# A change to a kernel

A Trainium2 kernel in raw Bass. Each change is traced through the code before it is run; then its result is given, and at the end why.

## The inputs

From the reference program:

~~~python
kernel_name = 'mk_conv_seq_d2_conv_nhwc192_r4_908793'
~~~

The reference program's inputs, by name, type and shape:

~~~text
x: float32 [32, 56, 56, 48]
L0_conv_W1: float32 [16, 48]
L0_conv_b1: float32 [16]
L0_conv_W2: float32 [16, 16]
L0_conv_b2: float32 [16]
L0_conv_mask_token: float32 [8, 16]
L0_conv_Wh: float32 [2304, 16]
L0_conv_bh: float32 [2304]
L0_conv_Wd: float32 [16, 48]
L0_conv_bd: float32 [16]
L0_conv_Wu: float32 [48, 16]
L0_conv_bu: float32 [48]
L1_conv_ln1_g: float32 [48]
L1_conv_ln1_b: float32 [48]
L1_conv_w_qkv: float32 [48, 144]
L1_conv_b_qkv: float32 [144]
L1_conv_bias_table: float32 [169, 6]
L1_conv_w_proj: float32 [48, 48]
L1_conv_b_proj: float32 [48]
L1_conv_ln2_g: float32 [48]
L1_conv_ln2_b: float32 [48]
L1_conv_w_ffn1: float32 [3, 3, 48, 192]
L1_conv_bn1_scale: float32 [192]
L1_conv_bn1_shift: float32 [192]
L1_conv_w_ffn2: float32 [1, 1, 192, 48]
L1_conv_bn2_scale: float32 [48]
L1_conv_bn2_shift: float32 [48]
~~~

## The kernel

This version passes the check below. Parts that the changes do not touch are left out, as marked.

~~~python
from contextlib import ExitStack
import numpy as np
import concourse.bass as bass
from concourse import mybir
F32 = mybir.dt.float32
F32R = mybir.dt.float32r
ALU = mybir.AluOpType
ACT = mybir.ActivationFunctionType
AX = mybir.AxisListType
B, H, W, C = 32, 56, 56, 48
D, M = 16, 8
WS, SHIFT, HEADS = 7, 3, 6
HD = C // HEADS
HID = 4 * C
HA, HB = 128, HID - 128
N = WS * WS
NWC = W // WS
# ... lines 18 to 30 left out
BO = 64
PP = BO + C
T2 = WS * W
RC = H // WS
CHUNKS = RC * B // 2
QP = BO + N
VW = 2 * HD + 2
HN = HEADS * N
DUOS = NWC // 2
YW = W + 2
TY = WS * YW
# ... lines 42 to 63 left out
PACK2 = Pack({
    "wq": (PP, PP), "wk": (PP, PP), "wv": (PP, 2 * C), "wvd": (PP, PP), "wp": (PP, PP),
    "g1": (PP, 1), "be1": (PP, 1), "bq": (PP, 1), "bk": (PP, 1), "bv": (PP, 1), "bp": (PP, 1),
    "g2": (PP, 1), "be2": (PP, 1), "rel": (QP, HN), "masked": (QP, 4 * N),
    "center": (PP, PP), "sum": (PP, PP), "head": (PP, HEADS), "eps": (PP, 1),
    "couple": (2 * N, 2), "own": (2 * N, 2 * HD), "ident": (QP, QP), "pick": (QP, 2 * N),
# ... lines 70 to 74 left out
def layer0(nc, x, pack, x1s):
    ctx = ExitStack()
    with ctx:
        def sb(name, shape, dtype=F32):
            return ctx.enter_context(nc.sbuf_tensor(name, shape, dtype))
        def sem(name):
            return ctx.enter_context(nc.semaphore(name))
# ... lines 82 to 104 left out
        ps = [ctx.enter_context(nc.psum_tensor(f"pa{i}", [128, 512], F32)) for i in range(8)]
# ... lines 106 to 120 left out
        def w(name):
            return PACK1.at(cw, name)
# ... lines 123 to 126 left out
        block = ctx.enter_context(nc.Block())
        @block.sync
        def _(sp):
# ... lines 130 to 134 left out
            def store(k, g):
                wrap = SHIFT * W
                for start, end, chunks in ((0, 3, 3), (3, 5, 5), (5, RC - 1, C1)):
                    sp.wait_ge(x1_done, (g * C1 + chunks) * PAIRS + 1)
                    for p in range(PAIRS):
                        pair = g * PAIRS + p
                        sp.dma_start(x1s[start:end, pair, :, :].rearrange("n c t -> c n t"),
                                     xt[k][:, p, wrap + start * T2:wrap + end * T2].rearrange(
                                         "c (n t) -> c n t", n=end - start)).then_inc(x_out[k], 16)
                        if start == 0:
                            sp.dma_start(x1s[RC - 1, pair, :, T2 - wrap:T2], xt[k][:, p, 0:wrap]).then_inc(x_out[k], 16)
                        if end == RC - 1:
                            sp.dma_start(x1s[RC - 1, pair, :, 0:T2 - wrap], xt[k][:, p, wrap + end * T2:HW]).then_inc(x_out[k], 16)
# ... lines 148 to 173 left out
        def _(pe):
            pe.wait_ge(weights_in, 16)
            pe.wait_ge(wu_set, 1)
            with pe.Fori(0, GROUPS // 2) as gg:
                for k in range(2):
                    g = gg * 2 + k
                    pe.wait_ge(x_in[k], gg * (PAIRS * 16) + PAIRS * 16)
                    for c in range(C1 + 2):
                        if c == FIRST:
                            pe.wait_ge(x_rest_in[k], gg * (PAIRS * 16) + PAIRS * 16)
                        if c < C1:
                            if c == 1:
                                pe.wait_ge(x1_done, g * (C1 * PAIRS) + 1)
                            for p in range(PAIRS):
                                if c >= 2 and p % 2 == 0:
                                    pe.wait_ge(relu_done, (g * C1 + c - 2) * 2 + p // 2 + 1)
                                mm = pe.matmul(ps[2 * (c % 2) + p // 2][64 * (p % 2):64 * (p % 2) + 64, 0:T1],
                                               w("w1d"), xt[k][:, p, cols(c)], start=True, stop=True)
                                if p % 2 == 1:
                                    mm.then_inc(in_mm, 1)
# ... lines 194 to 220 left out
                    for c in range(C1 + 1):
                        if c < C1:
                            if c >= 2:
                                pe.wait_ge(gelu_done, g * C1 + c - 1)
                            for i, (weights, image) in enumerate(((cwt_hi, down_hi), (cwt_hi, down_lo), (cwt_lo, down_hi))):
                                if c == 0 and i == 2:
                                    pe.wait_ge(cwt_set, g + 1)
                                for t in range(TAPS):
                                    mm = pe.matmul(ps[c % 2][:, 0:T1], weights[:, t, :, :].rearrange("q i c -> q (i c)"),
                                                   image[:, c * R1 + t // 3:c * R1 + t // 3 + R1, t % 3:t % 3 + W],
                                                   start=i == 0 and t == 0, stop=i == 2 and t == TAPS - 1)
                            mm.then_inc(conv_done, 1)
                        if c >= 1:
                            pe.wait_ge(conv_split, g * C1 + c)
                            for p in range(PAIRS):
# ... lines 236 to 238 left out
                                for i, (weights, image) in enumerate(((wu_hi, conv_hi), (wu_lo, conv_hi), (wu_hi, conv_lo))):
                                    mm = pe.matmul(ps[2 + p][0:P1, 0:T1], weights[:, rows], image[:, (c - 1) % 2, :],
                                                   start=i == 0, stop=i == 2)
                                mm.then_inc(up_done, 1)
        @block.scalar
        def _(act):
            act.wait_ge(weights_in, 16)
            act.wait_ge(pad_zero, 1)
            with act.Fori(0, GROUPS // 2) as gg:
                for k in range(2):
                    g = gg * 2 + k
                    for c in range(C1 + 1):
                        if c < C1:
                            if c >= 2:
                                act.wait_ge(down_split, g * C1 + c - 1)
                            for q in range(2):
                                act.wait_ge(in_mm, (g * C1 + c) * 2 + q + 1)
                                for i in range(2):
                                    rows = slice(64 * q + 32 * i, 64 * q + 32 * i + 32)
                                    ins = act.activation(mid[rows, c % 2, :], ps[2 * (c % 2) + q][64 * i + 32:64 * i + 64, 0:T1],
                                                         ACT.Gelu_apprx_sigmoid, bias=w("bd")[rows, :])
                                ins.then_inc(down_done, 1)
                            act.wait_ge(down_done, (g * C1 + c) * 2 + 2)
                            act.activation(down_hi[:, 1 + c * R1:1 + (c + 1) * R1, 1:1 + W],
                                           mid[:, c % 2, :].rearrange("q (r n) -> q r n", r=R1), ACT.Copy).then_inc(down_hi_set, 1)
                        if c >= 1:
                            act.wait_ge(w2_done, g * C1 + c)
                            act.activation(feat[:, cols(c - 1)], ps[4 + (c - 1) % 2][:, 0:T1], ACT.Identity,
                                           bias=w("b2")).then_inc(feat_done, 1)
                    act.wait_ge(nmax_done, g + 1)
                    act.activation(mask[:, :], mask[:, :], ACT.Exp, bias=nmax[:, :],
                                   accum_out=lsum[:, :]).then_inc(exp_done, 1)
                    for c in range(C1):
# ... lines 272 to 276 left out
                        act.activation(conv_hi[:, c % 2, :], mid[:, c % 2, :], ACT.Copy).then_inc(conv_hi_set, 1)
        @block.vector
        def _(dve):
# ... lines 280 to 284 left out
            with dve.Fori(0, GROUPS // 2) as gg:
                for k in range(2):
                    g = gg * 2 + k
                    for c in range(C1 + 2):
                        if c < C1:
                            if c >= 2:
                                dve.wait_ge(w2_done, g * C1 + c - 1)
                            for q in range(2):
                                dve.wait_ge(down_done, (g * C1 + c) * 2 + q + 1)
                                for i in range(2):
                                    rows = slice(64 * q + 32 * i, 64 * q + 32 * i + 32)
                                    ins = dve.tensor_scalar(hidden[rows, c % 2, :], ps[2 * (c % 2) + q][64 * i:64 * i + 32, 0:T1],
                                                            w("b1")[rows, :], 0.0, op0=ALU.add, op1=ALU.max)
                                ins.then_inc(relu_done, 1)
# ... lines 299 to 311 left out
                    for c in range(C1):
# ... lines 313 to 315 left out
                        dve.tensor_tensor_reduce(out=hidden[:, c % 2, :], in0=ps[6 + c % 2][:, 0:T1], in1=feat[:, cols(c)],
                                                 scale=1.0, scalar=0.0, op0=ALU.mult, op1=ALU.add,
# ... lines 318 to 323 left out
                    for s in range(2):
                        dve.tensor_tensor(mrep[:, s, :, :], ps[4][:, 0:GI].unsqueeze(2).to_broadcast([128, GI, D]),
                                          ci[:, s, :].unsqueeze(1).to_broadcast([128, GI, D]),
# ... lines 327 to 333 left out
                    for i in range(GI):
                        ins = dve.tensor_scalar(cwt_hi[:, :, i, :], cw_hi[:, :, :], image[:, i:i + 1], None, op0=ALU.mult)
                    ins.then_inc(cwt_hi_set, 1)
                    dve.wait_ge(cw_lo_set, g + 1)
                    for i in range(GI):
                        ins = dve.tensor_scalar(cwt_lo[:, :, i, :], cw_lo[:, :, :], image[:, i:i + 1], None, op0=ALU.mult)
                    ins.then_inc(cwt_set, 1)
                    for c in range(C1):
                        for p in range(PAIRS):
                            dve.wait_ge(up_done, (g * C1 + c) * PAIRS + p + 1)
                            dve.scalar_tensor_tensor(out=xt[k][:, p, cols(c)], in0=ps[2 + p][0:P1, 0:T1],
                                                     scalar=w("bu"), in1=xt[k][:, p, cols(c)],
                                                     op0=ALU.add, op1=ALU.add).then_inc(x1_done, 1)
def attention(nc, x1s, pack, x2s, ys):
    ctx = ExitStack()
    with ctx:
        def sb(name, shape, dtype=F32):
            return ctx.enter_context(nc.sbuf_tensor(name, shape, dtype))
        def sem(name):
            return ctx.enter_context(nc.semaphore(name))
        cw = sb("cw2", [128, PACK2.width])
        wqs, wks, wvs = sb("wqs", [PP, PP]), sb("wks", [PP, PP]), sb("wvs", [PP, 2 * C])
        bqs, bks, bvs, bps = sb("bqs", [PP, 1]), sb("bks", [PP, 1]), sb("bvs", [PP, 1]), sb("bps", [PP, 1])
        bias = sb("bias", [QP, 2, 2, HN])
        xin = [sb(f"xin{a}", [PP, WS, XP]) for a in range(2)]
        xres = [sb(f"xres{a}", [PP, WS, W]) for a in range(2)]
        xc = sb("xc", [PP, T2])
        sum_r = sb("sum_r", [PP, PP], F32R)
        sq = sb("sq", [PP, T2])
        sq_hi, sq_lo = sb("sq_hi", [PP, T2], F32R), sb("sq_lo", [PP, T2], F32R)
        sq2_hi, sq2_lo = sb("sq2_hi", [PP, T2], F32R), sb("sq2_lo", [PP, T2], F32R)
        lnv = sb("lnv", [PP, T2])
        rstd = sb("rstd", [PP, T2])
        h = sb("h", [PP, NWC, 2, N])
        ks = sb("ks", [PP, NWC, N])
        q = [sb(f"q{a}", [PP, NWC, N]) for a in range(2)]
        kex = [sb(f"kex{a}", [PP, NWC, HEADS, N]) for a in range(2)]
        vs = [sb(f"vs{a}", [2 * N, NWC * 2 * (HEADS // 2), VW]) for a in range(2)]
        s_sb = [sb(f"s{i}", [QP, 2, HN]) for i in range(2)]
        mx = [sb(f"mx{i}", [QP, 2, HEADS]) for i in range(2)]
        pt = [sb(f"pt{d}", [2 * N, 2, HEADS // 2, 2, N]) for d in range(DUOS)]
        rden = [sb(f"rden{half}", [QP, 4 * HEADS]) for half in range(2)]
        on = [sb(f"on{a}", [QP, NWC, C]) for a in range(2)]
        ot = sb("ot", [PP, WS, W])
# ... lines 378 to 387 stand in the diff
            sem("folded"), sem("bias_mm"), sem("biases"), sem("bp_mm"), sem("tables"), sem("pad_set"))
        sum_set = sem("sum_set")
        sq_split, sq2_split = sem("sq_split"), sem("sq2_split")
        x_in = [sem(f"at_x_in{a}") for a in range(2)]
        x2_out = [sem(f"x2_out{a}") for a in range(2)]
        y_out = [sem(f"y_out{a}") for a in range(2)]
        xres_in = [sem(f"xres_in{a}") for a in range(2)]
        wrapped = sem("wrapped")
        center_mm, xc_copied, squared, var_mm, ln_done, rstd_done, h_done, h_twice = (
            sem("center_mm"), sem("xc_copied"), sem("squared"), sem("var_mm"), sem("ln_done"), sem("rstd_done"), sem("h_done"),
            sem("h_twice"))
        q_mm, q_set, k_mm, k_set, v_mm, v_set, kex_set = (
            sem("q_mm"), sem("q_set"), sem("k_mm"), sem("k_set"), sem("v_mm"), sem("v_set"), sem("kex_set"))
        rden_set, o_set, ot_mm, ot_set, proj_mm, x2_set = (
            sem("rden_set"), sem("o_set"), sem("ot_mm"), sem("ot_set"), sem("proj_mm"), sem("x2_set"))
        center2_mm, xc2_copied, squared2, var2_mm, ln2_done, rstd2_done, ymul_done, y_set = (
            sem("center2_mm"), sem("xc2_copied"), sem("squared2"), sem("var2_mm"), sem("ln2_done"), sem("rstd2_done"),
            sem("ymul_done"), sem("y_set"))
        s_mm, s_biased, max_done, shifted, pool_shifted, exp_done, t_mm, pt_set, pv_mm = (
            sem("s_mm"), sem("s_biased"), sem("max_done"), sem("shifted"), sem("pool_shifted"), sem("exp_done"), sem("t_mm"),
            sem("pt_set"), sem("pv_mm"))
        def w(name):
            return PACK2.at(cw, name)
        pairs = B // 2
        def each_chunk(body):
# ... lines 413 to 416 left out
            for low, start, end in ((0, 1, split), (1, split, last)):
                with body.engine.Fori(start, end) as m:
                    body(m * 2, m, 0, low)
                    body(m * 2 + 1, m, 1, low)
            body(CHUNKS - 2, last, 0, 1)
            body(CHUNKS - 1, last, 1, 1)
        def at_edges(n):
            if isinstance(n, int):
                return n >= 2, n >= 1, n + 1 < CHUNKS, n + 2 < CHUNKS
            return True, True, True, True
        def by_head(tile):
            return tile[:, :, :].rearrange("q i (h k) -> q (i h) k", h=HEADS)
        def windows(ap):
            return ap.rearrange("c (r w k) -> c w r k", r=WS, w=NWC)
        block = ctx.enter_context(nc.Block())
        @block.sync
        def _(sp):
            sp.dma_start(cw[:, :], pack).then_inc(weights_in, 16)
            def load(n, a):
                for i in range(2):
                    sp.dma_start(xin[a][BO * i:BO * i + C, :, 0:W],
                                 x1s[n, C * i:C * i + C, :].rearrange("c (r n) -> c r n", r=WS)).then_inc(x_in[a], 16)
            def store(n, a):
                sp.wait_ge(x2_set, n + 1)
                sp.wait_ge(y_set, n + 1)
                for i in range(2):
                    sp.dma_start(x2s[n, C * i:C * i + C, :].rearrange("c (r n) -> c r n", r=WS),
                                 xo[a][BO * i:BO * i + C, :, :]).then_inc(x2_out[a], 16)
                    sp.dma_start(ys[n, C * i:C * i + C, :].rearrange("c (r n) -> c r n", r=WS),
                                 y[a][BO * i:BO * i + C, :, :]).then_inc(y_out[a], 16)
# ... lines 447 to 449 left out
            def load_residual(n, a):
                if at_edges(n)[0]:
                    sp.wait_ge(x2_set, n - 1)
                for i in range(2):
                    sp.dma_start(xres[a][BO * i:BO * i + C, :, :],
                                 x1s[n, C * i:C * i + C, :].rearrange("c (r n) -> c r n", r=WS)).then_inc(xres_in[a], 16)
# ... lines 456 to 477 left out
        def _(pool):
            for a in range(2):
                ins = pool.memset(xin[a][:, :, :], 0.0)
            ins.then_inc(xin_zeroed, 1)
            for a in range(2):
                pool.memset(xres[a][:, :, :], 0.0)
                ins = pool.memset(y[a][:, :, :], 0.0)
            ins.then_inc(zeroed, 1)
            pool.wait_ge(weights_in, 16)
            for a in range(2):
                ins = pool.tensor_copy(vs[a][:, :, 2 * HD:VW],
                                       w("couple").unsqueeze(1).to_broadcast([2 * N, NWC * 2 * (HEADS // 2), 2]))
            ins.then_inc(vones_set, 1)
# ... lines 491 to 493 left out
            def split_squares2(n):
                pool.wait_ge(squared2, n + 1)
                pool.tensor_tensor(sq2_lo[:, :], sq2[:, :], sq2_hi[:, :], ALU.subtract).then_inc(sq2_split, 1)
            def before_twice(n):
                pool.wait_ge(h_done, n + 1)
                if at_edges(n)[1]:
# ... lines 500 to 502 left out
            def shift(n):
                pool.wait_ge(max_done, n * DUOS + 2)
                pool.tensor_tensor(by_head(s_sb[1]), by_head(s_sb[1]),
                                   mx[1][:, :, :].rearrange("q i h -> q (i h)").unsqueeze(2).to_broadcast([QP, 2 * HEADS, N]),
                                   ALU.subtract).then_inc(pool_shifted, 1)
            def keys(n, a):
                pool.wait_ge(k_set, n + 1)
                if at_edges(n)[0]:
                    pool.wait_ge(s_mm, n * DUOS - DUOS)
                for win in range(NWC):
                    ins = pool.tensor_tensor(kex[a][:, win, :, :],
                                             ks[:, win, :].unsqueeze(1).to_broadcast([PP, HEADS, N]),
                                             w("head").unsqueeze(2).to_broadcast([PP, HEADS, N]), ALU.mult)
                    if win % 2 == 1:
                        ins.then_inc(kex_set, 1)
            def normalize2(n, m, a):
                pool.wait_ge(rstd2_done, n + 1)
                if at_edges(n)[0]:
                    pool.wait_ge(y_out[a], m * 32)
                pool.tensor_tensor(y[a][:, :, 1:1 + W], xc2[:, :].rearrange("c (r n) -> c r n", r=WS),
                                   rstd2[:, :].rearrange("c (r n) -> c r n", r=WS), ALU.mult).then_inc(ymul_done, 1)
            def body(n, m, a, low):
                before2, before, after, after2 = at_edges(n)
# ... lines 526 to 531 left out
                    before_twice(n + 1)
                if before2:
                    normalize2(n - 2, m - 1, a)
                if after:
                    twice()
                    keys(n + 1, 1 - a)
            split_squares(0)
            before_twice(0)
            twice()
            keys(0, 0)
            body.engine = pool
            each_chunk(body)
            last = CHUNKS // 2 - 1
            split_squares2(CHUNKS - 2)
            normalize2(CHUNKS - 2, last, 0)
            split_squares2(CHUNKS - 1)
            normalize2(CHUNKS - 1, last, 1)
        @block.tensor
        def _(pe):
            pe.wait_ge(weights_in, 16)
            for i, name in enumerate(("wq", "wk", "wvd")):
                mm = pe.matmul(ps_m[0][0:PP, i:i + 1], w(name), w("be1"), start=True, stop=True)
            mm.then_inc(bias_mm, 1)
            pe.wait_ge(biases, 3)
# ... lines 556 to 563 stand in the diff
                pe.wait_ge(kex_set, n * DUOS + d + 1)
                if not isinstance(n, int) or n * DUOS + d >= 1:
                    pe.wait_ge(s_biased, n * DUOS + d)
                pe.nop(nofuse=True)
# ... lines 568 to 574 stand in the diff
                t = n * DUOS + d
                pe.wait_ge(exp_done, t + 1)
                if not isinstance(n, int) or t >= 1:
                    pe.wait_ge(pt_set, t)
                for i in range(2):
                    for j in range(HEADS // 2):
                        part = slice(j * 2 * N, (j + 1) * 2 * N)
                        mm = pe.transpose(ps_t[0:2 * N, i, j * 2 * BO:j * 2 * BO + QP], s_sb[d % 2][:, i, part], w("ident"))
                mm.then_inc(t_mm, 1)
            def values(n, half, a):
                pe.wait_ge(pt_set, n * DUOS + 2 * half + 2)
                if half == 0:
                    pe.wait_ge(v_set, n * 2 + 2)
                if not isinstance(n, int) or n * 2 + half >= 1:
                    pe.wait_ge(o_set, n * 2 + half)
                for i in range(4):
                    win = 4 * half + i
                    for j in range(HEADS // 2):
                        for img in range(2):
                            block = (win * 2 + img) * (HEADS // 2) + j
                            mm = pe.matmul(ps_o[BO * img:BO * img + N, (i * (HEADS // 2) + j) * VW:(i * (HEADS // 2) + j + 1) * VW],
                                           pt[win // 2][:, img, j, win % 2, :], vs[a][:, block, :], start=True, stop=True)
# ... lines 597 to 607 stand in the diff
                pe.matmul(ps_m[bank][0:PP, 0:T2], lhs, rhs, start=True, stop=True).then_inc(signal, 1)
            def sum_squares(bank, hi, lo, signal):
                pe.matmul(ps_m[bank][0:PP, 0:T2], sum_r[:, :], hi[:, :], start=True, stop=False)
                pe.matmul(ps_m[bank][0:PP, 0:T2], sum_r[:, :], lo[:, :], start=False, stop=True).then_inc(signal, 1)
            def center(n, a):
                pe.wait_ge(wrapped, n + 1)
                misc(0, w("center"), xin[a][:, :, SHIFT:XP], center_mm)
            def variance(n):
                pe.wait_ge(sq_split, n + 1)
                sum_squares(0, sq_hi, sq_lo, var_mm)
            def queries(n):
                pe.wait_ge(h_done, n + 1)
                misc(1, wqs[:, :], h[:, :, 0, :], q_mm)
            def keys(n):
                misc(0, wks[:, :], h[:, :, 0, :], k_mm)
            def value_rows(n, half):
                if half == 0:
                    pe.wait_ge(h_twice, n + 1)
                    pe.wait_ge(q_set, n + 1)
                else:
                    pe.wait_ge(k_set, n + 1)
                for i in range(4):
                    win = 4 * half + i
                    mm = pe.matmul(ps_m[1 - half][0:2 * N, i * 2 * C:(i + 1) * 2 * C],
                                   h[:, win, :, :].rearrange("c i k -> c (i k)"), wvs[:, :], start=True, stop=True)
# ... lines 633 to 645 stand in the diff
                pe.wait_ge(v_set, n * 2 + 2)
                if after:
                    center(n + 1, 1 - a)
                if before:
                    transposes(n - 1, 3)
                if before2:
                    center2(n - 2, a)
                scores(n, 1, a)
                if before:
                    values(n - 1, 1, 1 - a)
                if after:
                    variance(n + 1)
                transposes(n, 0)
# ... lines 659 to 665 stand in the diff
                transposes(n, 1)
                scores(n, 3, a)
                if after:
                    keys(n + 1)
                    value_rows(n + 1, 0)
                values(n, 0, a)
                if before:
                    outputs(n - 1, 1 - a)
                if after:
                    value_rows(n + 1, 1)
                transposes(n, 2)
                if before:
                    project(n - 1)
            pe.wait_ge(biases, 4)
            pe.wait_ge(sum_set, 1)
            pe.wait_ge(o_rows_set, 1)
            center(0, 0)
            variance(0)
            queries(0)
            pe.wait_ge(ln_done, 1)
            keys(0)
            pe.wait_ge(vones_set, 1)
            value_rows(0, 0)
            value_rows(0, 1)
            body.engine = pe
            each_chunk(body)
            n = CHUNKS - 1
            center2(n - 1, 0)
# ... lines 694 to 700 stand in the diff
            variance2(n)
        @block.scalar
        def _(act):
            act.preload_act_table_set("natural_log_exp_and_others")
            def wrap(n, m, a):
                act.wait_ge(x_in[a], m * 32 + 32)
                act.activation(xin[a][:, :, W:XP], xin[a][:, :, 0:SHIFT], ACT.Copy).then_inc(wrapped, 1)
            def centered(n):
                act.wait_ge(center_mm, n + 1)
                if at_edges(n)[1]:
                    act.wait_ge(h_done, n)
                act.activation(xc[:, :], ps_m[0][0:PP, 0:T2], ACT.Copy).then_inc(xc_copied, 1)
            def squares():
                act.activation(sq[:, :], ps_m[0][0:PP, 0:T2], ACT.Square)
                act.activation(sq_hi[:, :], ps_m[0][0:PP, 0:T2], ACT.Square).then_inc(squared, 1)
            def ln(n):
                act.wait_ge(var_mm, n + 1)
                act.activation(lnv[:, :], ps_m[0][0:PP, 0:T2], ACT.Ln, bias=w("eps"), scale=1 / C).then_inc(ln_done, 1)
            def rsqrt(n):
                act.wait_ge(ln_done, n + 1)
                act.activation(rstd[:, :], lnv[:, :], ACT.Exp, scale=-0.5).then_inc(rstd_done, 1)
            def queries(n, a):
                act.wait_ge(q_mm, n + 1)
                if at_edges(n)[0]:
                    act.wait_ge(s_mm, n * DUOS - DUOS)
                act.activation(q[a][:, :, :], ps_m[1][0:PP, 0:T2].rearrange("c (w k) -> c w k", w=NWC),
                               ACT.Identity, bias=bqs[:, :]).then_inc(q_set, 1)
            def keys(n):
                act.wait_ge(k_mm, n + 1)
                if at_edges(n)[1]:
                    act.wait_ge(kex_set, n * DUOS)
                act.activation(ks[:, :, :], ps_m[0][0:PP, 0:T2].rearrange("c (w k) -> c w k", w=NWC),
                               ACT.Identity, bias=bks[:, :]).then_inc(k_set, 1)
            def outputs(n):
                act.wait_ge(ot_mm, n + 1)
# ... lines 736 to 742 stand in the diff
                else:
                    act.wait_ge(shifted, n * (DUOS - 1) + (1, 0, 2, 3)[d])
                act.activation(s_sb[d % 2][:, :, :], s_sb[d % 2][:, :, :], ACT.Exp).then_inc(exp_done, 1)
            def transposed(n, d):
                t = n * DUOS + d
                act.wait_ge(t_mm, t + 1)
                if at_edges(n)[1]:
                    act.wait_ge(pv_mm, n * 2 + d // 2 - 1)
                act.activation(pt[d][:, :, :, :, :].rearrange("q i j u n -> q i (j u) n"),
                               ps_t[0:2 * N, :, 0:HEADS * BO].rearrange("q i (g n) -> q i g n", n=BO)[:, :, :, 0:N],
                               ACT.Copy).then_inc(pt_set, 1)
            def centered2(n):
# ... lines 755 to 766 stand in the diff
                    act.wait_ge(ymul_done, n)
                act.activation(rstd2[:, :], lnv2[:, :], ACT.Exp, scale=-0.5).then_inc(rstd2_done, 1)
            def y_affine(n, a):
                act.wait_ge(ymul_done, n + 1)
                act.activation(y[a][:, :, 1:1 + W], y[a][:, :, 1:1 + W], ACT.Identity, bias=w("be2"),
                               scale=w("g2")).then_inc(y_set, 1)
            def body(n, m, a, low):
                before2, before, after, after2 = at_edges(n)
                if before:
                    transposed(n - 1, 2)
                    exps(n - 1, 3)
                if after:
                    centered(n + 1)
                if before:
                    transposed(n - 1, 3)
                if after:
                    squares()
                exps(n, 0)
                if before2:
                    centered2(n - 2)
                if after:
                    ln(n + 1)
                transposed(n, 0)
# ... lines 790 to 809 left out
            act.wait_ge(zeroed, 1)
            act.wait_ge(xin_zeroed, 1)
            wrap(0, 0, 0)
            wrap(1, 0, 1)
            centered(0)
            squares()
            ln(0)
            rsqrt(0)
            queries(0, 0)
            keys(0)
            body.engine = act
            each_chunk(body)
            n = CHUNKS - 1
            transposed(n, 2)
            exps(n, 3)
            centered2(n - 1)
            transposed(n, 3)
            ln2(n - 1)
            rsqrt2(n - 1)
            outputs(n)
            y_affine(n - 1, 0)
            centered2(n)
            ln2(n)
            rsqrt2(n)
# ... lines 834 to 841 stand in the diff
            dve.tensor_scalar(wqs[:, :], w("wq"), w("g1"), SCALE, op0=ALU.mult, op1=ALU.mult).then_inc(folded, 1)
            dve.tensor_scalar(wks[:, :], w("wk"), w("g1"), None, op0=ALU.mult).then_inc(folded, 1)
            dve.tensor_scalar(wvs[:, :], w("wv"), w("g1"), None, op0=ALU.mult).then_inc(folded, 1)
            masked = w("masked").rearrange("q (s k) -> q s k", s=4)
            for s in range(4):
                dve.tensor_tensor(bias[:, s // 2, s % 2, :].rearrange("q (h k) -> q h k", h=HEADS),
                                  w("rel").rearrange("q (h k) -> q h k", h=HEADS),
                                  masked[:, s, :].unsqueeze(1).to_broadcast([QP, HEADS, N]), ALU.add).then_inc(tables, 1)
            dve.wait_ge(bias_mm, 1)
            dve.tensor_scalar(bqs[:, :], ps_m[0][0:PP, 0:1], w("bq"), SCALE, op0=ALU.add, op1=ALU.mult).then_inc(biases, 1)
            dve.tensor_scalar(bks[:, :], ps_m[0][0:PP, 1:2], w("bk"), None, op0=ALU.add).then_inc(biases, 1)
            dve.tensor_scalar(bvs[:, :], ps_m[0][0:PP, 2:3], w("bv"), None, op0=ALU.add).then_inc(biases, 1)
            dve.wait_ge(bp_mm, 1)
            dve.tensor_scalar(bps[:, :], ps_m[0][0:PP, 3:4], w("bp"), None, op0=ALU.add).then_inc(biases, 1)
            dve.wait_ge(biases, 4)
            dve.wait_ge(tables, 4)
            dve.wait_ge(zeroed, 1)
            dve.engine_nop().then_inc(pad_set, 1)
# ... lines 860 to 873 stand in the diff
                s4 = by_head(s_sb[i])
                dve.wait_ge(s_biased, t + 1)
                mxi = mx[i][:, :, :].rearrange("q i h -> q (i h)")
                if d == 3:
                    dve.wait_ge(pool_shifted, n + 1)
                dve.tensor_reduce(mxi, s4, AX.X, ALU.max).then_inc(max_done, 1)
                if d == 1:
                    return
                dve.wait_ge(max_done, t + 1)
                dve.tensor_tensor(s4, s4, mxi.unsqueeze(2).to_broadcast([QP, 2 * HEADS, N]),
                                  ALU.subtract).then_inc(shifted, 1)
            def normalize(n):
                dve.wait_ge(rstd_done, n + 1)
                if at_edges(n)[1]:
                    dve.wait_ge(v_mm, n * 2)
                dve.tensor_tensor(h[:, :, 0, :].rearrange("c w (r k) -> c w r k", r=WS), windows(xc[:, :]), windows(rstd[:, :]),
                                  ALU.mult).then_inc(h_done, 1)
            def outputs(n, half, a):
                part = ps_o[0:QP, 0:4 * (HEADS // 2) * VW].rearrange("q (g v) -> q g v", v=VW)
                dve.wait_ge(pv_mm, n * 2 + half + 1)
                if at_edges(n)[1]:
                    dve.wait_ge(o_set, n * 2 + half - 1)
                dve.reciprocal(rden[half][:, :].rearrange("q (g i) -> q g i", i=2), part[:, :, 2 * HD:VW]).then_inc(rden_set, 1)
                dve.wait_ge(rden_set, n * 2 + half + 1)
                if half == 0 and at_edges(n)[0]:
                    dve.wait_ge(ot_mm, n - 1)
                dve.tensor_tensor(on[a][:, 4 * half:4 * half + 4, :].rearrange("q w (j i d) -> q (w j) i d", j=HEADS // 2, i=2),
                                  part[:, :, 0:2 * HD].rearrange("q g (i d) -> q g i d", i=2),
                                  rden[half][:, :].rearrange("q (g i) -> q g i", i=2).unsqueeze(3).to_broadcast(
                                      [QP, 4 * (HEADS // 2), 2, HD]), ALU.mult).then_inc(o_set, 1)
            def residual(n, m, a):
                dve.wait_ge(proj_mm, n + 1)
# ... lines 906 to 912 stand in the diff
                dve.scalar_tensor_tensor(out=xo[a][:, :, 0:SHIFT], in0=rolled[:, :, cut:W], scalar=bps[:, 0:1],
                                         in1=xres[a][:, :, 0:SHIFT], op0=ALU.add, op1=ALU.add).then_inc(x2_set, 1)
            def value_rows(n, half, a):
                dve.wait_ge(v_mm, n * 2 + half + 1)
                if half == 0 and at_edges(n)[0]:
                    dve.wait_ge(pv_mm, n * 2 - 2)
                blocks = 4 * 2 * (HEADS // 2)
                dve.tensor_tensor(vs[a][:, half * blocks:(half + 1) * blocks, 0:2 * HD],
                                  ps_m[1 - half][0:2 * N, 0:4 * 2 * C].rearrange("q (g c) -> q g c", g=blocks),
                                  w("own").unsqueeze(1).to_broadcast([2 * N, blocks, 2 * HD]), ALU.mult).then_inc(v_set, 1)
            def body(n, m, a, low):
                before2, before, after, _ = at_edges(n)
                for d in range(2):
                    add_tables(n, d, low)
                    shift(n, d)
                if before:
                    outputs(n - 1, 1, 1 - a)
                if after:
                    normalize(n + 1)
                add_tables(n, 2, low)
                shift(n, 2)
                add_tables(n, 3, low)
                if after:
# ... lines 936 to 951 left out
def feed_forward(nc, x2s, ys, pack, out):
    ctx = ExitStack()
    with ctx:
        def sb(name, shape, dtype=F32):
            return ctx.enter_context(nc.sbuf_tensor(name, shape, dtype))
        def sem(name):
            return ctx.enter_context(nc.semaphore(name))
# ... lines 959 to 966 left out
        yb = [sb(f"yb{a}", [BO, H * YW]) for a in range(2)]
# ... lines 968 to 974 left out
        ps_a = [ctx.enter_context(nc.psum_tensor(f"ps_a{i}", [128, 512], F32)) for i in range(4)]
        ps_b = [ctx.enter_context(nc.psum_tensor(f"ps_b{i}", [128, 512], F32)) for i in range(2)]
        ps_f = [ctx.enter_context(nc.psum_tensor(f"ps_f{i}", [128, 512], F32)) for i in range(2)]
# ... lines 978 to 989 left out
        def w(name):
            return PACK3.at(cw, name)
        def started(t, n):
            return not isinstance(t, int) or t >= n
# ... lines 994 to 1000 left out
        block = ctx.enter_context(nc.Block())
        @block.sync
        def _(sp):
            sp.dma_start(cw[:, :], pack).then_inc(weights_in, 16)
            def load_rows(pair, a, tile, first, channels, shift, move, signal):
                count = channels.stop - channels.start
                src = ys[:, pair, a * C + channels.start:a * C + channels.stop, :]
                mid = (RC - 1) * WS
# ... lines 1009 to 1011 left out
                low = H - SHIFT - mid - (1 if shift == 0 else 0)
                to += mid * YW
                sp.dma_start(tile[first:first + count, to:to + low * YW], src[RC - 1, :, 0:low * YW]).then_inc(signal, 16)
# ... lines 1015 to 1026 left out
            def load_x(pair, a):
                src = x2s[:, pair, a * C:(a + 1) * C, :]
                mid, edge = (RC - 1) * T2, SHIFT * W
                sp.dma_start(xr[a][:, edge:edge + mid].rearrange("c (n t) -> c n t", n=RC - 1),
                             src[0:RC - 1, :, :].rearrange("n c t -> c n t")).then_inc(x2_in[a], 16)
                sp.dma_start(xr[a][:, edge + mid:HW], src[RC - 1, :, 0:T2 - edge]).then_inc(x2_in[a], 16)
                sp.dma_start(xr[a][:, 0:edge], src[RC - 1, :, T2 - edge:T2]).then_inc(x2_in[a], 16)
# ... lines 1034 to 1060 left out
        def _(pool):
            for a in range(2):
                for row in (0, H - 1):
                    ins = pool.memset(ya[a][:, row * YW:(row + 1) * YW], 0.0)
            ins.then_inc(ya_zeroed, 1)
# ... lines 1066 to 1088 left out
        def _(pe):
            def pixels(tile, c, kw):
                return tile.rearrange("q (r n) -> q r n", r=H)[:, c * R1:(c + 1) * R1, kw:kw + W]
            def convolve_b(m, t, T):
                for i in range(2):
                    a = (T + i) // C1 % 2
                    if i == 0 or (T + i) % C1 == 0:
                        loads = (m * LOOP + (T + i) // C1) // 2 + 1 if isinstance(m, int) else m * (LOOP // 2) + (T + i) // C1 // 2 + 1
# ... lines 1097 to 1102 left out
                for tap in range(4):
                    for i in range(2):
                        a, c = (T + i) // C1 % 2, (T + i) % C1
                        bank = ps_b[pair % 2][HB * i:HB * i + HB, 0:T1]
                        if tap < 3:
                            mm = pe.matmul(bank, by_column[:, tap, HA:HID], pixels(ya[a][:, :], c, tap), start=tap == 0, stop=False)
                        else:
                            mm = pe.matmul(bank, w("wb")[0:C, HA:HID], pixels(yb[a][0:C, :], c, 0), start=False, stop=True)
                mm.then_inc(b_mm, 1)
# ... lines 1112 to 1146 left out
        def _(act):
            def hidden_a(t, T):
# ... lines 1149 to 1151 left out
                act.activation(hid_a[:, T % 2, :], ps_a[T % 4][:, 0:T1], ACT.Gelu, bias=w("t1a"), scale=w("s1a")).then_inc(gelu_a_done, 1)
# ... lines 1153 to 1155 left out
                act.activation(hid_a_hi[:, T % 4, :], hid_a[:, T % 2, :], ACT.Copy).then_inc(a_hi_set, 1)
            def gelu_b(m, t, T):
# ... lines 1158 to 1161 left out
                act.activation(hid_b[:, pair % 2, :], ps_b[pair % 2][:, 0:T1], ACT.Gelu, bias=w("t1b"),
                               scale=w("s1b")).then_inc(gelu_b_done, 1)
            def hidden_b(m, t, T):
# ... lines 1165 to 1168 left out
                act.activation(hid_b_sp[half, T % 4, :], hid_b[half, T // 2 % 2, :], ACT.Copy).then_inc(b_hi_set, 1)
            def add_shift(m, T):
# ... lines 1171 to 1175 left out
                act.activation(xr[a][:, cols], xr[a][:, cols], ACT.Identity, bias=w("t2")).then_inc(shift_added, 1)
# ... lines 1177 to 1189 left out
        def _(dve):
            for a in range(2):
                dve.memset(yb[a][:, (H - 1) * YW - 2:], 0.0)
                ins = dve.memset(yb[a][BO // 2:BO, 0:(H - 1) * YW - 2], 0.0)
            ins.then_inc(yb_zeroed, 1)
            dve.memset(wf_a[:, C:BO].bitcast(F32), 0.0)
            dve.memset(wf_b[:, C:BO].bitcast(F32), 0.0)
            dve.wait_ge(weights_in, 16)
            by_column = w("wa").rearrange("q (k m) -> q k m", k=3)
            pairs = ((wa_hi[:, :, :], wa_lo[:, :, :], by_column[:, :, 0:HA]),
                     (wb_hi[:, :], wb_lo[:, :], w("wb")[:, 0:HA]),
                     (wf_a[:, 0:C], wf_a[:, BO:PP], w("wfa")),
                     (wf_b[:, 0:C], wf_b[:, BO:PP], w("wfb")))
# ... lines 1203 to 1207 left out
            def split(m, t, T):
# ... lines 1209 to 1217 left out
                dve.tensor_copy(yb_sp[0:BO, px], yb[a][:, px]).then_inc(yb_hi_set, 1)
                dve.wait_ge(yb_hi_set, t + 1)
                dve.tensor_tensor(yb_sp[BO:PP, px], yb[a][0:C, px], yb_sp[0:C, px], ALU.subtract).then_inc(y_b_set, 1)
# ... lines 1221 to 1228 left out
            def add_result(t, T):
# ... lines 1230 to 1233 left out
                dve.scalar_tensor_tensor(out=xr[a][:, cols], in0=ps_f[T % 2][0:C, 0:T1], scalar=w("s2"),
                                         in1=xr[a][:, cols], op0=ALU.mult, op1=ALU.add).then_inc(f_half_added, 1)
                dve.wait_ge(f_half_added, t + 1)
                dve.scalar_tensor_tensor(out=xr[a][:, cols], in0=ps_f[T % 2][BO:PP, 0:T1], scalar=w("s2"),
                                         in1=xr[a][:, cols], op0=ALU.mult, op1=ALU.add).then_inc(result, 1)
# ... lines 1239 to 1254 left out
def program(nc, x, pack1, pack2, pack3, out):
    scratch = (RC, B // 2, 2 * C, T2)
# ... lines 1257 to 1289 left out
def both(v):
    out = np.zeros((PP,) + v.shape[1:], np.float32)
    out[0:C] = v
    out[BO:PP] = v
    return out
def diagonal(v):
    out = np.zeros((PP, PP), np.float32)
    out[0:C, 0:C] = v
    out[BO:PP, BO:PP] = v
    return out
def packed_attention(ln1_g, ln1_b, w_qkv, b_qkv, bias_table, w_proj, b_proj, ln2_g, ln2_b):
    r, c = (v.reshape(-1) for v in np.meshgrid(np.arange(WS), np.arange(WS), indexing="ij"))
    place = (r[:, None] - r[None, :] + WS - 1) * (2 * WS - 1) + (c[:, None] - c[None, :] + WS - 1)
    rel = bias_table[place].transpose(0, 2, 1)
    cut = WS - SHIFT
    row_cut = (r[:, None] < cut) != (r[None, :] < cut)
    col_cut = (c[:, None] < cut) != (c[None, :] < cut)
    none = np.zeros((N, N), bool)
    masked = np.zeros((QP, 4, N), np.float32)
    masked[0:N] = np.stack([none, none, row_cut, row_cut], 1) * np.float32(-100.0)
    masked[BO:QP] = np.stack([none, col_cut, row_cut, row_cut | col_cut], 1) * np.float32(-100.0)
    rels = np.zeros((QP, HEADS, N), np.float32)
    rels[0:N] = rels[BO:QP] = rel
    wv = np.zeros((PP, 2 * C), np.float32)
    wv[0:C, 0:C] = w_qkv[:, 2 * C:]
    wv[BO:PP, C:] = w_qkv[:, 2 * C:]
    head = np.kron(np.eye(HEADS), np.ones((HD, 1)))
    pick = np.zeros((QP, 2 * N), np.float32)
    pick[0:N, 0:N] = np.eye(N)
    pick[BO:QP, N:] = np.eye(N)
    third = [slice(i * C, (i + 1) * C) for i in range(3)]
    return PACK2.filled({
        "wq": diagonal(w_qkv[:, third[0]]), "wk": diagonal(w_qkv[:, third[1]]), "wv": wv,
        "wvd": diagonal(w_qkv[:, third[2]]), "wp": diagonal(w_proj),
# ... lines 1324 to 1326 left out
        "center": diagonal(np.eye(C) - 1 / C), "sum": diagonal(np.ones((C, C))),
        "head": both(head), "eps": np.full(PP, EPS, np.float32), "couple": np.kron(np.eye(2), np.ones((N, 1))),
        "own": np.kron(np.eye(2), np.ones((N, HD))), "ident": np.eye(QP), "pick": pick,
# ... lines 1330 to 1361 left out
~~~

## The check

Each version is built for the chip and then run in the instruction-level simulator with its race detector on. The run must end, and the outputs must be finite and agree with the reference within bounds. A version can fail by a data race, a semaphore race, a deadlock, NaN or inf, wrong values, a read of memory that it has not written, or a refusal by the build. The simulator fills memory that was never written with NaN and refuses most reads of bytes that still belong to an earlier tile. The race detector takes semaphore waits and drains, with what follows from them, as order. Queue order serves between TensorE's matmuls and transposes, except in the row-tile case below; on another engine it does not order a compute instruction's write after an earlier compute instruction's read, whatever the distance. It also counts as data races, when nothing orders them, two engines on one PSUM bank and 32-partition quadrant, reads included; two matmuls from different row tiles of one tiling mode into one bank and quadrant; and two Pool instructions in which different Q7 cores both read or both write the same 16 partitions, the cores being counted from each operand's start partition. A wait on an engine's compute instruction covers its earlier compute instructions. Most reads of SBUF or PSUM bytes last written under another tensor's name are refused, padding included.

## Change 1, to the kernel above

~~~diff
--- before.py
+++ after.py
@@ -378,10 +378,10 @@
         xo = [sb(f"xo{a}", [PP, WS, W]) for a in range(2)]
         xc2, sq2, lnv2, rstd2 = sb("xc2", [PP, T2]), sb("sq2", [PP, T2]), sb("lnv2", [PP, T2]), sb("rstd2", [PP, T2])
         y = [sb(f"y{a}", [PP, WS, YW]) for a in range(2)]
-        ps_s = [ctx.enter_context(nc.psum_tensor(f"ps_s{i}", [128, 512], F32)) for i in range(3)]
+        ps_s = ctx.enter_context(nc.psum_tensor("ps_s", [128, 2, 512], F32))
         ps_t = ctx.enter_context(nc.psum_tensor("ps_t", [128, 2, 512], F32))
         ps_o = ctx.enter_context(nc.psum_tensor("ps_o", [128, 512], F32))
-        ps_m = [ctx.enter_context(nc.psum_tensor(f"ps_m{i}", [128, 512], F32)) for i in range(2)]
+        ps_m = [ctx.enter_context(nc.psum_tensor(f"ps_m{i}", [128, 512], F32)) for i in range(3)]
         weights_in, xin_zeroed, zeroed, vones_set = sem("at_weights_in"), sem("xin_zeroed"), sem("at_zeroed"), sem("vones_set")
         o_rows_set = sem("o_rows_set")
         folded, bias_mm, biases, bp_mm, tables, pad_set = (
@@ -556,8 +556,6 @@
             pe.matmul(ps_m[0][0:PP, 3:4], w("wp"), bvs[:, :], start=True, stop=True).then_inc(bp_mm, 1)
             pe.wait_ge(pad_set, 1)
             pe.wait_ge(folded, 3)
-            def score_bank(d, img):
-                return ps_s[(2 * d + img) % 3]
             def scores(n, d, a):
                 if d == 0:
                     pe.wait_ge(q_set, n + 1)
@@ -568,7 +566,7 @@
                 for u in range(2):
                     for img in range(2):
                         win, group = 2 * d + u, slice(BO * img, BO * img + C)
-                        mm = pe.matmul(score_bank(d, img)[BO * u:BO * u + N, 0:HN], q[a][group, win, :],
+                        mm = pe.matmul(ps_s[BO * u:BO * u + N, img, 0:HN], q[a][group, win, :],
                                        kex[a][group, win, :, :].rearrange("c h k -> c (h k)"), start=True, stop=True)
                 mm.then_inc(s_mm, 1)
             def transposes(n, d):
@@ -597,11 +595,11 @@
                 mm.then_inc(pv_mm, 1)
             def outputs(n, a):
                 pe.wait_ge(o_set, n * 2 + 2)
-                if at_edges(n + 1)[2]:
-                    pe.wait_ge(v_set, n * 2 + 5)
+                if at_edges(n)[1]:
+                    pe.wait_ge(ln2_done, n)
                 for win in range(NWC):
                     for img in range(2):
-                        mm = pe.matmul(ps_m[1][BO * img:BO * img + C, win * N:(win + 1) * N], on[a][:, win, :],
+                        mm = pe.matmul(ps_m[2][BO * img:BO * img + C, win * N:(win + 1) * N], on[a][:, win, :],
                                        w("pick")[:, img * N:(img + 1) * N], start=True, stop=True)
                 mm.then_inc(ot_mm, 1)
             def misc(bank, lhs, rhs, signal):
@@ -633,13 +631,13 @@
                 mm.then_inc(v_mm, 1)
             def project(n):
                 pe.wait_ge(ot_set, n + 1)
-                misc(1, w("wp"), ot[:, :, :], proj_mm)
+                misc(2, w("wp"), ot[:, :, :], proj_mm)
             def center2(n, a):
                 pe.wait_ge(x2_set, n + 1)
-                misc(1, w("center"), xo[a][:, :, :], center2_mm)
+                misc(2, w("center"), xo[a][:, :, :], center2_mm)
             def variance2(n):
                 pe.wait_ge(sq2_split, n + 1)
-                sum_squares(1, sq2_hi, sq2_lo, var2_mm)
+                sum_squares(2, sq2_hi, sq2_lo, var2_mm)
             def body(n, m, a, low):
                 before2, before, after, _ = at_edges(n)
                 scores(n, 0, a)
@@ -659,7 +657,6 @@
                 scores(n, 2, a)
                 if before2:
                     variance2(n - 2)
-                    pe.wait_ge(ln2_done, n - 1)
                 if after:
                     pe.wait_ge(ln_done, n + 2)
                     queries(n + 1)
@@ -694,7 +691,6 @@
             transposes(n, 3)
             variance2(n - 1)
             values(n, 1, 1)
-            pe.wait_ge(ln2_done, n)
             outputs(n, 1)
             project(n)
             center2(n, 1)
@@ -736,7 +732,7 @@
                 if at_edges(n)[1]:
                     act.wait_ge(proj_mm, n)
                 act.activation(ot[:, :, :].rearrange("c r (w k) -> c w r k", w=NWC),
-                               ps_m[1][0:PP, 0:T2].rearrange("c (w r k) -> c w r k", w=NWC, r=WS), ACT.Copy).then_inc(ot_set, 1)
+                               ps_m[2][0:PP, 0:T2].rearrange("c (w r k) -> c w r k", w=NWC, r=WS), ACT.Copy).then_inc(ot_set, 1)
             def exps(n, d):
                 if d == 1:
                     act.wait_ge(pool_shifted, n + 1)
@@ -755,12 +751,12 @@
                 act.wait_ge(center2_mm, n + 1)
                 if at_edges(n)[1]:
                     act.wait_ge(ymul_done, n)
-                act.activation(xc2[:, :], ps_m[1][0:PP, 0:T2], ACT.Copy).then_inc(xc2_copied, 1)
-                act.activation(sq2[:, :], ps_m[1][0:PP, 0:T2], ACT.Square)
-                act.activation(sq2_hi[:, :], ps_m[1][0:PP, 0:T2], ACT.Square).then_inc(squared2, 1)
+                act.activation(xc2[:, :], ps_m[2][0:PP, 0:T2], ACT.Copy).then_inc(xc2_copied, 1)
+                act.activation(sq2[:, :], ps_m[2][0:PP, 0:T2], ACT.Square)
+                act.activation(sq2_hi[:, :], ps_m[2][0:PP, 0:T2], ACT.Square).then_inc(squared2, 1)
             def ln2(n):
                 act.wait_ge(var2_mm, n + 1)
-                act.activation(lnv2[:, :], ps_m[1][0:PP, 0:T2], ACT.Ln, bias=w("eps"), scale=1 / C).then_inc(ln2_done, 1)
+                act.activation(lnv2[:, :], ps_m[2][0:PP, 0:T2], ACT.Ln, bias=w("eps"), scale=1 / C).then_inc(ln2_done, 1)
             def rsqrt2(n):
                 act.wait_ge(ln2_done, n + 1)
                 if at_edges(n)[1]:
@@ -834,8 +830,8 @@
             y_affine(n, 1)
         @block.vector
         def _(dve):
-            for i in range(3):
-                dve.memset(ps_s[i][BO // 2:BO, :], 0.0)
+            dve.memset(ps_s[BO // 2:BO, :, :], 0.0)
+            dve.memset(ps_m[2][BO // 2:BO, :], 0.0)
             dve.memset(ps_o[BO // 2:BO, :], 1.0).then_inc(o_rows_set, 1)
             dve.wait_ge(weights_in, 16)
             dve.tensor_copy(sum_r[:, :], w("sum")).then_inc(sum_set, 1)
@@ -860,14 +856,12 @@
             def add_tables(n, d, low):
                 t = n * DUOS + d
                 i = d % 2
-                for k in range(2):
-                    if k == 0:
-                        dve.wait_ge(s_mm, t + 1)
-                    if k == 0 and (not isinstance(n, int) or t >= 2):
-                        dve.wait_ge(t_mm, t - 1)
-                    ins = dve.tensor_tensor(s_sb[i][:, k, :], ps_s[(2 * d + k) % 3][0:QP, 0:HN],
-                                      bias[:, low, int(d == DUOS - 1), :], ALU.add)
-                ins.then_inc(s_biased, 1)
+                dve.wait_ge(s_mm, t + 1)
+                if not isinstance(n, int) or t >= 2:
+                    dve.wait_ge(t_mm, t - 1)
+                dve.tensor_tensor(s_sb[i][:, :, :], ps_s[0:QP, :, 0:HN],
+                                  bias[:, low, int(d == DUOS - 1), :].unsqueeze(1).to_broadcast([QP, 2, HN]),
+                                  ALU.add).then_inc(s_biased, 1)
             def shift(n, d):
                 t = n * DUOS + d
                 i = d % 2
@@ -906,7 +900,7 @@
                 dve.wait_ge(xres_in[a], m * 32 + 32)
                 if at_edges(n)[0]:
                     dve.wait_ge(x2_out[a], m * 32)
-                rolled = ps_m[1][0:PP, 0:T2].rearrange("c (r n) -> c r n", r=WS)
+                rolled = ps_m[2][0:PP, 0:T2].rearrange("c (r n) -> c r n", r=WS)
                 cut = W - SHIFT
                 dve.scalar_tensor_tensor(out=xo[a][:, :, SHIFT:W], in0=rolled[:, :, 0:cut], scalar=bps[:, 0:1],
                                          in1=xres[a][:, :, SHIFT:W], op0=ALU.add, op1=ALU.add)
~~~

### Trace

1. Hunks in order.
- H1: `ps_s` goes from three one-bank tensors to one `[128, 2, 512]` tensor; `ps_m` goes from two tensors to three.
- H2: `score_bank` is removed.
- H3: score matmuls write `ps_s[BO*u:BO*u+N, img, 0:HN]`.
- H4: PE `outputs` drops the `v_set` wait, gains `ln2_done >= n`, and writes `ps_m[2]`.
- H5: `project`, `center2`, `variance2` move from bank 1 to bank 2.
- H6, H7: two PE waits on `ln2_done` are removed (body, tail).
- H8, H9: ACT `outputs`, `centered2`, `ln2` read `ps_m[2]`.
- H10: DVE memsets `ps_s` rows 32:64 in one instruction and adds a memset of `ps_m[2]` rows 32:64.
- H11: `add_tables` becomes one `tensor_tensor` over both banks.
- H12: `residual` reads `ps_m[2]`.

2. PSUM space: `ps_s` 2 + `ps_t` 2 + `ps_o` 1 + `ps_m` 3 = 8 banks of 2 KiB, exactly 16 KiB per partition. It fits.

3. Score matmuls. N = 49, HN = 294, QP = 113, DUOS = 4. `group` is partitions 0:48 for img 0 and 64:112 for img 1, two row tiles. The Trainium skill, page "PSUM — Partial Sum Buffer", states that different row tiles must not write one bank at once. With img as the bank index, img 0 always writes bank 0 and img 1 bank 1; 294 columns stay within a bank. No two row tiles meet.

4. Reuse of `ps_s`. Every `scores(n, d)` now overwrites both banks. Is the previous read finished? `pe.wait_ge(s_biased, n * DUOS + d)`: for t = 1 it needs 1, raised by `add_tables` of t = 0; for t = 7 it needs 7, raised by t = 6; CHUNKS = 128, so the last t = 511 needs 511. The single new instruction raises `s_biased` once per t, as before, and reads both banks. The read waits `s_mm >= t + 1`. Both directions are ordered.

5. The new `add_tables` operands: out `[113, 2, 294]`, one PSUM input stepping 512 elements into the next bank of the same tensor row, one SBUF input broadcast with step 0. Only one tensor input is in PSUM. Rows read, 0:113: matmuls write 0:49 and 64:113, the memset covers 32:64 under the name `ps_s`. The `t_mm >= t - 1` wait protecting `s_sb[i]` is kept.

6. Memset order. DVE runs the `ps_s` memset, the `ps_m[2]` memset, then the `ps_o` memset carrying `o_rows_set`. The three touch different banks. A wait covers the engine's earlier instructions, and PE has `pe.wait_ge(o_rows_set, 1)` before `center(0, 0)`, so all PE writes to these banks follow them.

7. First read of `ps_m[2]`. Chunk 0 has no `before`; chunk 1 runs `outputs(0)`, writing rows 0:48 and 64:112, columns 0:392. ACT reads rows 0:112. Rows 48:64 were earlier filled by full-height writes to bank 1; now the memset on 32:64 supplies them, ordered through `o_rows_set` then `ot_mm`. Later `project` and `center2` write all 112 rows with finite values. No unwritten byte is read.

8. Chain on bank 2, PE order: body(n) has `center2(n-2)`, `variance2(n-2)`, `outputs(n-1)`, `project(n-1)`; body(n+1) starts again with `center2(n-1)`.
- `center2(k)` overwrites what `residual(k)` read: it waits `x2_set >= k + 1`, raised by the second `scalar_tensor_tensor`, covering the first.
- `variance2(k)` overwrites what `centered2(k)` read: it waits `sq2_split >= k + 1`; Pool waited `squared2 >= k + 1`, raised by ACT's last of three reads.
- `outputs(k)` overwrites what `ln2(k-1)` read: it waits `ln2_done >= k`. For k = 0 the wait is skipped (`at_edges(0)[1]` false) and no variance preceded. For k = 1 in body(2), `ln2(0)` gives 1. For k = 127 in the tail, `ln2(126)` gives 127, the same value the removed tail wait had.
- `project(k)` overwrites what ACT `outputs(k)` read: it waits `ot_set >= k + 1`.
Each reader waits on its own matmul semaphore. The chain is closed on every link.

9. Removed waits, seen from bank 1. Remaining users in body(n): `queries(n+1)`, then `value_rows(n+1, 0)` (`ps_m[1 - half]`).
- `value_rows(n+1, 0)` after ACT's read of the queries: waits `q_set >= n + 2`.
- `queries(n+1)` after DVE's read `value_rows(n, 0)`: body(n) has `pe.wait_ge(v_set, n * 2 + 2)` earlier, which counts both halves of chunk n.
- The removed `v_set >= n*2 + 5` guarded `outputs` overwriting bank 1 and has no object now. Did `value_rows(n+1, 1)` on bank 0 lean on it? It waits `k_set >= n + 2` itself, and `center(n+2)` follows the body's `v_set` wait.

10. Did bank 0 lean on the removed `ln2_done >= n - 1`? `keys(n+1)` overwrites what `ln(n+1)` read; `pe.wait_ge(ln_done, n + 2)` remains just before `queries`. `variance(n+1)` waits `sq_split`, unchanged.

11. Other buffers the removed body wait might have covered by transitivity, between `variance2(n-2)` and `outputs(n-1)`: `queries`, `transposes(n, 1)`, `scores(n, 3)`, `keys`, `value_rows(.,0)`, `values(n, 0)`. `transposes(n, 1)` waits `pt_set >= t` for `ps_t`; `values` waits `o_set` for `ps_o`. Readers signalled by these matmuls write `q[a]` (waits `s_mm`), `ks` (waits `kex_set`), `vs` (waits `pv_mm`), `pt` (waits `pv_mm`). Could `h_done`-side writes depend on it? `normalize(n+1)` precedes `queries`, so not. `sq2_hi` and `sq2_lo`: ACT `centered2(k+1)` waits `center2_mm`, issued on PE after `variance2(k)`, and that wait covers the earlier matmul; its write after Pool's read follows from `sq2_split` through the same path. `lnv2`: `ln2(k+1)` writes after `rsqrt2(k)` read it on ACT; `centered2(k+1)` waits `ymul_done >= k + 1`, which follows `rstd2_done`. `ot`: waits `proj_mm`. All hold by their own lines.

12. Removed `v_set` wait and DVE coverage: it told PE that DVE had finished `value_rows(n+1, 0)`. `on[a]` is covered by `o_set >= n*2 + 2`, retained. DVE's later writes to `s_sb`, `mx`, `h`, `rden` carry printed waits not routed through `ot_mm`.

13. Deadlock. The `ln2_done` wait keeps its value (k = n - 1 in body(n)) and moves later in PE's stream; the other wait is dropped. Whatever met it at the earlier point meets it later. Parts of the ACT and DVE bodies are left out, but loosened waits add no cycle. With fewer waits in the loop, `ln2_done` is still raised by one engine in order, so no ambiguous count arises.

14. Weighing. No fault was found. The riskiest new access is `outputs(k)` writing `ps_m[2]` after `ln2(k-1)`, closed by `pe.wait_ge(ln2_done, n)`; next is ACT's first read of rows 48:64, closed by the added memset and `o_rows_set`. The arithmetic is unchanged. The version is expected to pass.

Verdict before the run: it passes the check (chance of passing: 85 in 100).

### Result

The version passed the check. It also gave the right result on a Trainium2 chip.

## Why change 1 passed

A near version read memory that it had not written, or went out of bounds:

~~~text
RuntimeError: Attempt to read data for psum tensor ps_m2 (id: 14) accessed memory that's potentially conflicting with
  - pa7 (line 105, 
~~~

From that version to this one:

~~~diff
--- before.py
+++ after.py
@@ -832,4 +832,5 @@
         def _(dve):
             dve.memset(ps_s[BO // 2:BO, :, :], 0.0)
+            dve.memset(ps_m[2][BO // 2:BO, :], 0.0)
             dve.memset(ps_o[BO // 2:BO, :], 1.0).then_inc(o_rows_set, 1)
             dve.wait_ge(weights_in, 16)
~~~

The change gives the output chain its own bank, `ps_m[2]`. The first matmul to write it is PE `outputs`, which fills only `BO * img:BO * img + C`, rows 0:48 and 64:112, columns 0:392. ACT `outputs` then reads `ps_m[2][0:PP, 0:T2]`, rows 0:112. Rows 48:64, 16 of them, get no matmul before that read.

In the kernel before the change these lines used `ps_m[1]`, where `queries(0)` had already written rows 0:112 through `misc(1, ...)`. A fresh bank has no such writer. The line `dve.memset(ps_m[2][BO // 2:BO, :], 0.0)` writes rows 32:64 under the name `ps_m2`. It precedes the memset raising `o_rows_set`, which PE waits on, and ACT follows through `ot_mm`.

The near version lacks exactly that line. Its message names a read of `ps_m2` conflicting with `pa7`, a PSUM tensor of `layer0`. The reading instruction is not named; it is likely ACT `outputs` of chunk 0. The deciding rule is the check's: most reads of bytes last written under another tensor's name are refused.

The Trainium skill, page "PSUM — Partial Sum Buffer", states that PSUM keeps its old data. On a chip the near version (not run) would copy leftovers into `ot`; the zeros of `diagonal(w_proj)` cancel them only if they are finite.

The trace in hindsight. Step 7 decided it: it found rows 48:64 of `ps_m[2]` unwritten by `outputs`, named the full-height writes to bank 1 that had covered them, and closed the gap with the memset and `o_rows_set`. Step 14 ranked the `ln2_done` wait as the riskiest access and the memset second; the near run shows a failure only for the memset, and dropping the wait is not run. Step 13 argued deadlock with parts of the ACT and DVE bodies left out, and steps 11 and 12 traced indirect orderings without them; the pass with the race detector on settles those for the simulator. Step 5's two-bank read gave right values in the simulator and on the chip.

To carry over. When a chain of matmuls moves to a newly allocated PSUM tensor, compare the rows its first writer fills with the rows its first reader takes, and find who writes the difference under the new name; the old bank's earlier full-height writer does not move with it.
